# A change to a kernel

A Trainium2 kernel in raw Bass. Each change is traced through the code before it is run; then its result is given, and at the end why.

## The inputs

From the reference program:

~~~python
kernel_name = 'mk_macaron_d1_jaxref_r8_4f45bb'
~~~

The reference program's inputs, by name, type and shape:

~~~text
L0_attn_x: float32 [8, 1024, 128]
L0_attn_time_decay: float32 [128]
L0_attn_time_first: float32 [128]
L0_attn_time_mix_k: float32 [1, 1, 128]
L0_attn_time_mix_v: float32 [1, 1, 128]
L0_attn_time_mix_r: float32 [1, 1, 128]
L0_attn_Wk: float32 [128, 128]
L0_attn_Wv: float32 [128, 128]
L0_attn_Wr: float32 [128, 128]
L0_attn_Wo: float32 [128, 128]
L0_ffn_Wq: float32 [128, 512]
L0_ffn_Wkv: float32 [128, 1024]
L0_ffn_Ws: float32 [128, 8]
L0_ffn_Wo: float32 [8, 64, 128]
L0_ffn_bo: float32 [8, 128]
~~~

## The kernel

This version passes the check below. Parts that the changes do not touch are left out, as marked.

~~~python
from contextlib import ExitStack
import concourse.bass as bass
from concourse import mybir
F32 = mybir.dt.float32
F32R = mybir.dt.float32r
BF16 = mybir.dt.bfloat16
I32 = mybir.dt.int32
U32 = mybir.dt.uint32
ALU = mybir.AluOpType
ACT = mybir.ActivationFunctionType
AX = mybir.AxisListType
P = 128
NB, T, C = 8, 1024, 128
NT = T // P
H, DH, TOPK = 8, 64, 3
NS = (TOPK * T + H * (P - 1)) // P
SLOTS = NS * P
EPS = 1e-5
NEG_INF = -1e38
SCALE = DH ** -0.5
GATE_CHAIN, WKV_CHAIN = 62, 13
WORK = 6336
AHEAD, SCORED, BEHIND = 3, 2, 2
STATS_STEP, LN_STEP, TURN_STEP, LOGIT_STEP, RANK_STEP, KEY_STEP = 4, 8, 8, 9, 15, NS - SCORED
VALUE_TILES = {-3: (0, 1, 2), -2: (3, 4, 5), -1: (6, 7)}
class Chain:
    def __init__(self, eng, sem, start, passed=None):
        self.eng, self.sem, self.start, self.passed, self.n = eng, sem, start, passed, 0
    def done(self, ins):
        self.n += 1
        ins.then_inc(self.sem, 1)
    def wait(self):
        self.eng.wait_ge(self.sem, self.start + self.n)
        if self.passed is not None:
            self.eng.sem_inc(self.passed, 1)
    def link(self, ins):
        self.done(ins)
        self.wait()
class Tile:
    def __init__(self, t, least, half):
        self.t, self.least, self.par, self.same = t, least, least % 2, half
    def live(self):
        return 0 <= self.least < NS
class Step:
    def __init__(self, s, i=None):
        self.s, self.i = s, i
    def tile(self, c):
        t = self.s + c
        if self.i is None:
            return Tile(t, t, t // 2)
        return Tile(self.i * 2 + t, t, self.i + t // 2)
def pipeline(eng, step, between):
    s = -AHEAD
    for stop, looped in ((10, 0), (14, 1), (16, 0), (26, 1), (NS + BEHIND, 0)):
        if looped:
            with eng.Fori(0, (stop - s) // 2) as i:
                for par in range(2):
                    step(Step(s + par, i))
            s = stop
        while s < stop:
            between(s)
            step(Step(s))
            s += 1
def build(nc, x_in, time_decay, time_first, mix_k, mix_v, mix_r, rk_w, rv_w, rr_w, ro_w,
          q_w, kv_w, s_w, o_w, o_b, out):
    ctx = ExitStack()
    with ctx:
        def sb(name, shape, dt=F32):
            return ctx.enter_context(nc.sbuf_tensor(name, shape, dt))
        def sem(name):
            return ctx.enter_context(nc.semaphore(name))
        x_slots = nc.dram_tensor("x_slots", (2 * SLOTS, C), F32, kind="Internal").ap()
        y_slots = nc.dram_tensor("y_slots", (2 * SLOTS, C), F32, kind="Internal").ap()
        x = sb("x", [P, NB * T])
        A_hi = sb("A_hi", [P, H * T], F32R)
        A_lo = sb("A_lo", [P, H * T], F32R)
        V = sb("V", [P, H, NT, 2, DH], F32R)
        xn = sb("xn", [P, NT * C])
        xT = sb("xT", [P, 1 + T])
        pT = sb("pT", [P, 2, 2, T], F32R)
        V_now = sb("V_now", [P, 2, NT * 2 * DH], F32R)
# ... lines 82 to 84 left out
        GT = sb("GT", [P, H, C])
# ... lines 86 to 90 left out
        ident = sb("ident", [P, P])
# ... lines 92 to 96 left out
        rw_T = sb("rw_T", [P, 4, C])
        cols = sb("cols", [P, 6])
# ... lines 99 to 119 left out
        work = sb("work", [P, WORK])
        at = 0
        def take(*shape):
            nonlocal at
            n = 1
            for d in shape:
                n *= d
            names = "abc"[:len(shape)]
            v = work[:, at:at + n]
            at += n
            if len(shape) > 1:
                v = v.rearrange(f"p ({' '.join(names)}) -> p {' '.join(names)}", **dict(zip(names, shape)))
            return v
# ... lines 133 to 143 left out
        wqT, wkT = take(H, C)[0:DH], take(H, C)[0:DH]
        zeros = take(C)
        rw_raw = take(4, C)
        ones_f, ones_h, iota_f = take(P), take(H, H), take(32 * H // 4 * 4)
        iota_i = iota_f.bitcast(I32)
        assert at <= work.shape[1]
        def area(i, n=T):
            return work[:, i * (T + 2):i * (T + 2) + n]
        S = ctx.enter_context(nc.psum_tensor("S", [P, 2, T], F32))
        TP = ctx.enter_context(nc.psum_tensor("TP", [P, T], F32))
        OB = ctx.enter_context(nc.psum_tensor("OB", [P, 512], F32))
        MB = ctx.enter_context(nc.psum_tensor("MB", [P, 512], F32))
        xT_ps, y_ps, gT_ps = MB[:, 0:128], MB[:, 128:256], MB[0:NT * H, 256:384]
        logit_ps, rank_ps, count_ps = MB[:, 384:448], MB[:, 384:448], MB[:, 448:456]
# ... lines 158 to 162 left out
        stats_made, mv_made, rstd_made, xn_made = sem("stats_made"), sem("mv_made"), sem("rstd_made"), sem("xn_made")
        xn_turned, xT_made = sem("xn_turned"), sem("xT_made")
# ... lines 165 to 173 left out
        v_now_made, o_made, rden_made, oT_made = sem("v_now_made"), sem("o_made"), sem("rden_made"), sem("oT_made")
        oT_half, y_made, y_copied = sem("oT_half"), sem("y_made"), sem("y_copied")
        dense_made, gT_turned, gT_made, b_made, b_added = (sem("dense_made"), sem("gT_turned"), sem("gT_made"),
                                                           sem("b_made"), sem("b_added"))
        y_stored = [sem(f"y_stored{i}") for i in range(2)]
        y_gathered, ffn_done = [sem(f"y_gathered{j}") for j in range(TOPK)], sem("ffn_done")
        mixed, kvr_made, r_exp_made = sem("mixed"), sem("kvr_made"), sem("r_exp_made")
        arg_made, exp_made, rw_made, ro_made, wkv_done = (sem("arg_made"), sem("exp_made"), sem("rw_made"),
                                                          sem("ro_made"), sem("wkv_done"))
        gate_chain, wkv_chain, add_chain, pow_chain = (sem("gate_chain"), sem("wkv_chain"), sem("add_chain"),
                                                       sem("pow_chain"))
        stored = sem("stored")
        passed = sem("passed")
        NCONST = 13
        NLOAD = NB + 6 + 4 + 5
        NDMA = TOPK * NT * 16
        COMBINE = 8
        block = ctx.enter_context(nc.Block())
        V_all = V[:, :, :, :, :].rearrange("p h n a d -> p (h n a d)")
        def head_on(eng, b, t):
            return nc.values_load(head_of[0:1, bass.ds((b % 2) * 32 + t, 1)], engines=[eng.engine], min_val=0, max_val=H - 1,
                                  skip_runtime_bounds_check_because="it counts the heads that start no later than the "
                                  "tile, less one: head 0 always does, and there are H")
        def key_heads(s):
            return range(2 * (s - KEY_STEP), 2 * (s - KEY_STEP) + 2)
        def runs(eng, layer, run):
            with eng.Fori(0, NB - 1) as b:
                run(b, b + layer * NB, True)
            run(NB - 1, NB - 1 + layer * NB, False)
        @block.sync
        def _(sp):
            for b in range(NB):
                sp.dma_start(x[:, b * T:(b + 1) * T].rearrange("p (n c) -> p n c", c=C),
                             x_in[b].rearrange("(n p) c -> p n c", p=P)).then_inc(loaded, 16)
            sp.dma_start(wq_raw, q_w).then_inc(loaded, 16)
            sp.dma_start(wk_raw, kv_w[:, 0:512]).then_inc(loaded, 16)
            sp.dma_start(wv[:, :], kv_w[:, 512:1024]).then_inc(loaded, 16)
            sp.dma_start(ws[:, :], s_w).then_inc(loaded, 16)
            for i in range(2):
                sp.dma_start(wo[i * DH:(i + 1) * DH, :].rearrange("d (h e) -> d h e", h=H),
                             o_w.rearrange("h d e -> d h e")).then_inc(loaded, 16)
            sp.wait_ge(bias_made, 1)
            for n in range(NT):
                sp.dma_start(bias[n * H:(n + 1) * H, n * C:(n + 1) * C], o_b).then_inc(bias_made, 16)
            for i, w in enumerate((rk_w, rv_w, rr_w, ro_w)):
                sp.dma_start(rw_raw[:, i, :], w).then_inc(loaded, 16)
            for i, v in enumerate((time_decay, time_first)):
                sp.dma_start(cols[:, i:i + 1], v.rearrange("(c o) -> c o", o=1)).then_inc(loaded, 16)
            for i, v in enumerate((mix_k, mix_v, mix_r)):
                sp.dma_start(cols[:, 2 + i:3 + i], v.rearrange("a b c -> c (a b)")).then_inc(loaded, 16)
            sp.wait_ge(pool_setup, 1)
            for half in (x_slots[0:SLOTS], x_slots[SLOTS:2 * SLOTS], y_slots[SLOTS:2 * SLOTS]):
                sp.dma_start(half.rearrange("(n p) c -> p n c", p=P),
                             zeros.unsqueeze(1).broadcast_to([P, NS, C])).then_inc(zeroed, 16)
            def load(b, f, a):
                first = (b % 2) * SLOTS
                sp.dma_start(xs[:, a.par, :], x_slots[bass.ds(first + a.t * P, P), :]).then_inc(xs_loaded[a.par], 16)
            def load_first_two(b, f):
                sp.wait_ge(scattered, (f + 1) * NDMA)
                for t in range(2):
                    load(b, f, Tile(t, t, 0))
            def run(b, f, more):
                def step(st):
                    a = st.tile(AHEAD + 1)
                    if a.least >= 2 and a.live():
                        sp.wait_ge(xs_turned, f * NS + a.t - 1)
                        load(b, f, a)
                    if more and st.s == NS:
                        sp.wait_ge(xs_turned, f * NS + NS)
                        load_first_two(b + 1, f + 1)
                    y = st.tile(-BEHIND)
                    if y.live():
                        sp.wait_ge(y_copied, f * NS + y.t + 1)
                        sp.dma_start(y_slots[bass.ds((b % 2) * SLOTS + y.t * P, P), :], y_sb[:, y.par, :]).then_inc(y_stored[y.par], 16)
                pipeline(sp, step, lambda s: None)
            for layer in range(2):
                load_first_two(0, layer * NB)
                runs(sp, layer, run)
            sp.wait_ge(ffn_done, 2 * NB)
            for b in range(NB):
                sp.dma_start(out[b].rearrange("(n p) c -> p n c", p=P),
                             x[:, b * T:(b + 1) * T].rearrange("p (n c) -> p n c", c=C)).then_inc(stored, 16)
            sp.wait_ge(stored, 16 * NB)
        @block.gpsimd
        def _(pool):
# ... lines 259 to 277 left out
            def root(r):
                pool.wait_ge(mv_made, r + 1)
                pool.sem_inc(passed, 1)
                pool.tensor_scalar(rstd[:, 0, :], mv[:, :, 1], EPS, None, ALU.add).then_inc(pow_chain, 1)
                pool.wait_ge(pow_chain, r + 1)
                pool.tensor_tensor(rstd[:, 1, :], rstd[:, 0, :], powr[:, :], ALU.pow).then_inc(rstd_made, 1)
            def gates(b, f):
                ch = Chain(pool, gate_chain, f * GATE_CHAIN, passed)
                low = lower[:, :, :].unsqueeze(1).broadcast_to([P, NT, H, H])
                def total(src, tmp, dst):
                    ch.link(pool.tensor_tensor(tmp[..., 0:4], src[..., 0:4], src[..., 4:8], ALU.add))
                    ch.link(pool.tensor_tensor(tmp[..., 0:2], tmp[..., 0:2], tmp[..., 2:4], ALU.add))
                    ch.link(pool.tensor_tensor(dst, tmp[..., 0:1], tmp[..., 1:2], ALU.add))
                def by_head(i):
                    return small[:, i, :].rearrange("p (n h) -> p n h", h=H)
# ... lines 293 to 344 left out
                assert ch.n == GATE_CHAIN, ch.n
                pool.tensor_scalar(slot_next[:, :, :], slot_f[:, :, :], flip[:, 0:1], None, ALU.add).then_inc(slots_made, 1)
            def prepare(b, f, r):
                root(r)
                gates(b, f)
                pool.wait_ge(slots_made, f + 1)
                pool.sem_inc(passed, 1)
                for j in range(TOPK):
                    for n in range(NT):
                        pool.indirect_dma_start(
                            out=x_slots, out_offset=bass.IndirectOffsetOnAxis(ap=slot_next[:, j, n:n + 1], axis=0),
                            in_=xn[:, n * C:(n + 1) * C], in_offset=None).then_inc(scattered, 16)
            def turn_over(f):
                ch = Chain(pool, add_chain, f * COMBINE)
                ch.done(pool.tensor_copy(slot_now[:, :, :], slot_next[:, :, :]))
                ch.link(pool.tensor_copy(gate_now[:, :, :], gate_next[:, :, :]))
            def combine(b, f):
# ... lines 362 to 366 left out
                def gather(j):
                    for n in range(NT):
                        pool.indirect_dma_start(
                            out=y_got[:, j % 2, n * C:(n + 1) * C], out_offset=None, in_=y_slots,
                            in_offset=bass.IndirectOffsetOnAxis(ap=slot_now[:, j, n:n + 1], axis=0)).then_inc(y_gathered[j], 16)
                gather(0)
                gather(1)
# ... lines 374 to 385 left out
            def ffn(layer):
                f0 = layer * NB
                prepare(0, f0, 2 * layer * NB)
                turn_over(f0)
                def run(b, f, more):
                    if more:
                        prepare(b + 1, f + 1, f + (layer * NB + 1))
                    combine(b, f)
                    if more:
                        turn_over(f + 1)
                runs(pool, layer, run)
            pool.wait_ge(zeroed, 48)
            ffn(0)
            with pool.Fori(0, NB) as b:
                root(b + NB)
            ffn(1)
        @block.scalar
        def _(act):
            act.wait_ge(w_turned, 1)
            act.activation(wqT.rearrange("p h c -> p (h c)"), S[0:DH, 0, :], ACT.Copy).then_inc(w_copied, 1)
            act.activation(wkT.rearrange("p h c -> p (h c)"), S[0:DH, 1, :], ACT.Copy).then_inc(w_copied, 1)
            act.activation(rw_T[:, :, :].rearrange("p a b -> p (a b)"), TP[:, 0:512], ACT.Copy).then_inc(w_copied, 1)
            act.wait_ge(g_made, 1)
            act.activation(GT[:, :, :].rearrange("p h c -> p (h c)"), S[:, 0, :], ACT.Copy, scale=SCALE).then_inc(g_copied, 1)
            act.wait_ge(loaded, 16 * NLOAD)
            act.activation(cols[:, 5:6], cols[:, 0:1], ACT.Exp).then_inc(cols_made, 1)
            def transpose_out(r):
                act.wait_ge(xn_turned, r + 1)
                act.activation(xT[:, 1:1 + T], TP[:, :], ACT.Copy).then_inc(xT_made, 1)
            def gate_exp(f):
                act.wait_ge(logits_made, f + 1)
                act.activation(eg, logit_ps, ACT.Exp, scale=-1.0).then_inc(eg_made, 1)
            def rank_copy(f):
                act.wait_ge(rank_made, f + 1)
                act.activation(ranks_sb[:, :], MB[:, 384:456], ACT.Copy).then_inc(rank_copied, 1)
            def keys(f, heads):
                for h in heads:
                    act.wait_ge(a_made, f * H + (h + 1))
                    act.activation(A_hi[:, h * T:(h + 1) * T], S[:, h % 2, :], ACT.Copy).then_inc(a_hi_made, 1)
            def values(f, tiles):
                for n in tiles:
                    act.wait_ge(v_made, f * NT + (n + 1))
                    act.activation(V[:, :, n, 0, :], TP[:, (n % 2) * 512:(n % 2) * 512 + 512].rearrange("p (h d) -> p h d", h=H),
                                   ACT.Copy).then_inc(v_hi_made, 1)
            def weights_turned_out(f):
                act.wait_ge(gT_turned, f + 1)
                act.activation(gT[:, :], gT_ps, ACT.Copy).then_inc(gT_made, 1)
            def run(layer, b, f, more):
                act.wait_ge(slots_made, f + 1)
                act.sem_inc(passed, 1)
                def step(st):
                    a, e, p, y = (st.tile(c) for c in (AHEAD, 1, 0, -BEHIND))
                    if p.live():
                        for i in range(2):
                            act.wait_ge(p_turned, (f * NS + p.t) * 2 + (i + 1))
                            if p.least >= 2:
                                act.wait_ge(o_made, f * NS + p.t - 1)
                            act.activation(pT_hi[:, p.par, i * 512:(i + 1) * 512], TP[:, i * 512:(i + 1) * 512],
                                           ACT.Copy).then_inc(pT_hi_made, 1)
                    if y.live():
                        act.wait_ge(y_made, f * NS + y.t + 1)
                        act.wait_ge(rden_made, f * NS + y.t + 1)
                        if a.live():
                            act.wait_ge(xs_turned, f * NS + a.t + 1)
                        if more and st.s == LOGIT_STEP:
                            gate_exp(f + 1)
                        if more and st.s == RANK_STEP:
                            rank_copy(f + 1)
                            weights_turned_out(f + 1)
                        if y.least >= 2:
                            act.wait_ge(y_stored[y.par], (f * (16 - y.par) + y.same) * 16)
                        act.activation(y_sb[:, y.par, :], y_ps, ACT.Copy, scale=rden[:, y.par:y.par + 1]).then_inc(y_copied, 1)
                    if a.live():
                        act.wait_ge(xs_turned, f * NS + a.t + 1)
                        if a.least >= 2:
                            act.wait_ge(s_made, f * NS + a.t - 1)
                        act.activation(xs_hi[:, a.par, :], xT_ps, ACT.Copy).then_inc(xs_hi_made, 1)
                    if p.live():
                        in_V = act.snap(head_on(act, b, p.t) * (NT * 2 * DH))
                        act.activation(V_now[:, p.par, :], V_all[:, bass.ds(in_V, NT * 2 * DH)].bitcast(F32),
                                       ACT.Copy).then_inc(v_now_made, 1)
                    if e.live():
                        act.wait_ge(max_made, f * NS + e.t + 1)
                        if e.least >= 2:
                            act.wait_ge(p_turned, (f * NS + e.t) * 2 - 2)
                        act.activation(probs[:, e.par, :], S[:, e.par, :], ACT.Exp, bias=mx[:, e.par:e.par + 1],
                                       accum_out=den[:, bass.ds(e.t, 1)]).then_inc(p_made, 1)
                    if more and st.s == TURN_STEP:
                        transpose_out(f + (layer * NB + 1))
                    if st.s in VALUE_TILES:
                        values(f, VALUE_TILES[st.s])
                    if more and st.s > KEY_STEP:
                        keys(f + 1, key_heads(st.s - 1))
                pipeline(act, step, lambda s: None)
                if more:
                    keys(f + 1, key_heads(NS + BEHIND - 1))
            def ffn(layer):
                f0 = layer * NB
                transpose_out(2 * layer * NB)
                gate_exp(f0)
                rank_copy(f0)
                weights_turned_out(f0)
                keys(f0, range(H))
                runs(act, layer, lambda b, f, more: run(layer, b, f, more))
            ffn(0)
            with act.Fori(0, NB) as b:
                transpose_out(b + NB)
                act.wait_ge(kvr_made, b * 3 + 3)
                act.activation(xT[:, 1:1 + T], TP[:, :], ACT.Exp, scale=-1.0).then_inc(r_exp_made, 1)
                for i, a in enumerate((1, 2, 3, 4)):
                    act.wait_ge(arg_made, b * 4 + (i + 1))
                    act.activation(area(a), area(a), ACT.Exp).then_inc(exp_made, 1)
            ffn(1)
        @block.vector
        def _(dve):
            dve.memset(bias[:, :], 0.0).then_inc(bias_made, 1)
            dve.wait_ge(cols_made, 1)
            dve.wait_ge(consts, NCONST)
            dve.tensor_scalar(cols[:, 5:6], cols[:, 5:6], -1.0, None, ALU.mult).then_inc(cols_made, 1)
            dve.wait_ge(cols_made, 2)
            def norm_stats(b, r):
                for n in range(NT):
                    ins = dve.bn_stats(stats[:, n, :], x[:, bass.ds(b * T + n * C, C)])
                ins.then_inc(stats_made, 1)
                dve.wait_ge(stats_made, r + 1)
                dve.sem_inc(passed, 1)
                for n in range(NT):
                    ins = dve.bn_aggr(mv[:, n, :], stats[:, n, :])
                ins.then_inc(mv_made, 1)
            def norm_apply(b, r):
                dve.wait_ge(rstd_made, r + 1)
                for n in range(NT):
                    ins = dve.tensor_scalar(xn[:, n * C:(n + 1) * C], x[:, bass.ds(b * T + n * C, C)],
                                            mv[:, n, 0:1], rstd[:, 1, n:n + 1], ALU.subtract, ALU.mult)
                ins.then_inc(xn_made, 1)
            def gate_scores(f):
                dve.wait_ge(eg_made, f + 1)
                dve.tensor_scalar(eg, eg, 1.0, None, ALU.add).then_inc(eg1_made, 1)
                dve.wait_ge(eg1_made, f + 1)
                dve.reciprocal(sg.rearrange("p n h -> p (n h)"), eg).then_inc(sg_made, 1)
            def keys(f, heads):
                for h in heads:
                    dve.wait_ge(a_hi_made, f * H + (h + 1))
                    dve.tensor_tensor(A_lo[:, h * T:(h + 1) * T], S[:, h % 2, :],
                                      A_hi[:, h * T:(h + 1) * T].bitcast(F32), ALU.subtract).then_inc(a_lo_made, 1)
            def values(f, tiles):
                for n in tiles:
                    dve.wait_ge(v_hi_made, f * NT + (n + 1))
                    dve.tensor_tensor(V[:, :, n, 1, :], TP[:, (n % 2) * 512:(n % 2) * 512 + 512].rearrange("p (h d) -> p h d", h=H),
                                      V[:, :, n, 0, :].bitcast(F32), ALU.subtract).then_inc(v_lo_made, 1)
            def add_bias(b, f):
                dve.wait_ge(b_made, f + 1)
                xb = x[:, bass.ds(b * T, T)]
                dve.tensor_tensor(xb, TP[:, :], xb, ALU.add).then_inc(b_added, 1)
            def run(layer, b, f, more):
                def step(st):
                    o = st.tile(-BEHIND)
                    if o.live():
                        dve.wait_ge(p_made, f * NS + o.t + 1)
                        if o.least >= 2:
                            dve.wait_ge(y_copied, f * NS + o.t - 1)
                        dve.reciprocal(rden[:, o.par:o.par + 1], den[:, bass.ds(o.t, 1)]).then_inc(rden_made, 1)
                        dve.wait_ge(o_made, f * NS + o.t + 1)
                        dve.tensor_copy(oT[:, o.par, :], o_ps[:, 0:P]).then_inc(oT_half, 1)
                        dve.wait_ge(oT_half, f * NS + o.t + 1)
                        dve.tensor_tensor(oT[:, o.par, :], o_ps[:, P:2 * P], oT[:, o.par, :], ALU.add).then_inc(oT_made, 1)
                    if more and st.s > KEY_STEP:
                        keys(f + 1, key_heads(st.s - 1))
                    p = st.tile(0)
                    if p.live():
                        for i in range(2):
                            part = slice(i * 512, (i + 1) * 512)
                            dve.wait_ge(pT_hi_made, (f * NS + p.t) * 2 + (i + 1))
                            dve.tensor_tensor(pT_lo[:, p.par, part], TP[:, part], pT_hi[:, p.par, part].bitcast(F32),
                                              ALU.subtract).then_inc(pT_lo_made, 1)
                    a = st.tile(AHEAD)
                    if a.live():
                        dve.wait_ge(xs_hi_made, f * NS + a.t + 1)
                        dve.tensor_tensor(xs_lo[:, a.par, :], xT_ps, xs_hi[:, a.par, :].bitcast(F32),
                                          ALU.subtract).then_inc(xs_lo_made, 1)
                    m = st.tile(SCORED)
                    if m.live():
                        dve.wait_ge(s_made, f * NS + m.t + 1)
                        dve.tensor_reduce(mx[:, m.par:m.par + 1], S[:, m.par, :], AX.X, ALU.max, negate=True).then_inc(max_made, 1)
                    if more and st.s == LOGIT_STEP:
                        gate_scores(f + 1)
                    if more and st.s == RANK_STEP:
                        add_bias(b + 1, f + 1)
                    if st.s in VALUE_TILES:
                        values(f, VALUE_TILES[st.s])
                def between(s):
                    if more and s == STATS_STEP:
                        norm_stats(b + 1, f + (layer * NB + 1))
                    if more and s == LN_STEP:
                        dve.wait_ge(scattered, (f + 1) * NDMA)
                        norm_apply(b + 1, f + (layer * NB + 1))
                pipeline(dve, step, between)
                if more:
                    keys(f + 1, key_heads(NS + BEHIND - 1))
            def ffn(layer):
                norm_stats(0, 2 * layer * NB)
                norm_apply(0, 2 * layer * NB)
                gate_scores(layer * NB)
                add_bias(0, layer * NB)
                keys(layer * NB, range(H))
                runs(dve, layer, lambda b, f, more: run(layer, b, f, more))
            def time_mix(b):
                r = b + NB
                norm_stats(b, r)
                norm_apply(b, r)
                ch = Chain(dve, wkv_chain, b * WKV_CHAIN)
                now, last = xT[:, 1:1 + T], xT[:, 0:T]
                dve.wait_ge(xT_made, r + 1)
                ch.link(dve.tensor_tensor(area(0), now, last, ALU.subtract))
                for i in range(3):
                    dve.scalar_tensor_tensor(out=area(1 + i), in0=area(0), scalar=cols[:, 2 + i:3 + i], in1=last,
                                             op0=ALU.mult, op1=ALU.add).then_inc(mixed, 1)
                k, v = S[:, 0, :], S[:, 1, :]
                pp, aa, bb = area(0, T + 1), area(5, T + 1), area(0, T + 1)
                p_new, p_old = pp[:, 1:1 + T], pp[:, 0:T]
                tmp, e_r = xn[:, :], xT[:, 1:1 + T]
                w, u = cols[:, 5:6], cols[:, 1:2]
                dve.wait_ge(kvr_made, b * 3 + 2)
                dve.wait_ge(mixed, b * 3 + 3)
                dve.memset(pp[:, 0:1], NEG_INF)
                dve.memset(aa[:, 0:1], 0.0)
                ch.link(dve.tensor_tensor_scan(p_new, w.broadcast_to([P, T]), k, NEG_INF, ALU.add, ALU.max))
                dve.scalar_tensor_tensor(out=area(1), in0=p_old, scalar=w, in1=p_new,
                                         op0=ALU.add, op1=ALU.subtract).then_inc(arg_made, 1)
                dve.tensor_tensor(area(2), k, p_new, ALU.subtract).then_inc(arg_made, 1)
                ch.link(dve.scalar_tensor_tensor(out=tmp, in0=k, scalar=u, in1=p_old, op0=ALU.add, op1=ALU.max))
                dve.wait_ge(kvr_made, b * 3 + 3)
                dve.tensor_tensor(area(3), p_old, tmp, ALU.subtract).then_inc(arg_made, 1)
                dve.scalar_tensor_tensor(out=area(4), in0=k, scalar=u, in1=tmp,
                                         op0=ALU.add, op1=ALU.subtract).then_inc(arg_made, 1)
                dve.wait_ge(exp_made, b * 4 + 2)
                dve.wait_ge(arg_made, b * 4 + 4)
                dve.memset(bb[:, 0:1], 0.0)
                ch.done(dve.tensor_tensor_scan(bb[:, 1:1 + T], area(1), area(2), 0.0, ALU.mult, ALU.add))
                ch.link(dve.tensor_tensor(tmp, area(2), v, ALU.mult))
                ch.link(dve.tensor_tensor_scan(aa[:, 1:1 + T], area(1), tmp, 0.0, ALU.mult, ALU.add))
                dve.wait_ge(exp_made, b * 4 + 4)
                ch.done(dve.tensor_tensor(area(1), area(3), aa[:, 0:T], ALU.mult))
                ch.done(dve.tensor_tensor(area(2), area(4), v, ALU.mult))
                ch.link(dve.tensor_tensor(tmp, area(3), bb[:, 0:T], ALU.mult))
                ch.done(dve.tensor_tensor(area(1), area(1), area(2), ALU.add))
                ch.link(dve.tensor_tensor(tmp, tmp, area(4), ALU.add))
                dve.wait_ge(r_exp_made, b + 1)
                ch.link(dve.scalar_tensor_tensor(out=tmp, in0=e_r, scalar=1.0, in1=tmp, op0=ALU.add, op1=ALU.mult))
                ch.link(dve.reciprocal(tmp, tmp))
                assert ch.n == WKV_CHAIN, ch.n
                dve.tensor_tensor(area(2), area(1), tmp, ALU.mult).then_inc(rw_made, 1)
                dve.wait_ge(ro_made, b + 1)
                xb = x[:, bass.ds(b * T, T)]
                dve.tensor_tensor(xb, TP[:, :], xb, ALU.add).then_inc(wkv_done, 1)
                dve.wait_ge(wkv_done, b + 1)
            dve.wait_ge(cols_made, 2)
            dve.wait_ge(loaded, 16 * NLOAD)
            dve.wait_ge(zeroed, 48)
            dve.wait_ge(g_copied, 1)
            ffn(0)
            dve.wait_ge(ffn_done, NB)
            with dve.Fori(0, NB) as b:
                time_mix(b)
            ffn(1)
        @block.tensor
        def _(pe):
            pe.wait_ge(loaded, 16 * NLOAD)
            pe.wait_ge(consts, NCONST)
            for i, w in enumerate((wq_raw, wk_raw)):
# ... lines 656 to 665 left out
            pe.wait_ge(bias_made, 1 + NT * 16)
            def turn(r):
                pe.wait_ge(xn_made, r + 1)
                for n in range(NT):
                    ins = pe.transpose(TP[:, n * P:(n + 1) * P], xn[:, n * C:(n + 1) * C], ident[:, :])
                ins.then_inc(xn_turned, 1)
            def xT_tile(n):
                return xT[:, 1 + n * P:1 + (n + 1) * P]
            def logits(f):
                for n in range(NT):
                    ins = pe.matmul(logit_ps[:, n * H:(n + 1) * H], xT_tile(n), ws[:, :], start=True, stop=True)
                ins.then_inc(logits_made, 1)
            def ranks(f):
                pe.wait_ge(dense_made, f + 1)
                pe.sem_inc(passed, 1)
                pe.transpose(gT_ps, dense[:, :], ident[:, :]).then_inc(gT_turned, 1)
                pe.wait_ge(mask_made, f + 1)
                m = mask_b[:, :, :].rearrange("p n h -> p (n h)")
# ... lines 684 to 690 left out
            def biases(f):
                pe.wait_ge(gT_made, f + 1)
                for i in range(2):
                    ins = pe.matmul(TP[:, i * 512:(i + 1) * 512], gT[:, :], bias[:, i * 512:(i + 1) * 512], start=True, stop=True)
                ins.then_inc(b_made, 1)
            def keys(f, heads):
                for h in heads:
                    if h >= 2:
                        pe.wait_ge(a_lo_made, f * H + (h - 1))
                    for i in range(2):
                        ins = pe.matmul(S[:, h % 2, i * 512:(i + 1) * 512], GT[:, h, :],
                                        xT[:, 1 + i * 512:1 + (i + 1) * 512], start=True, stop=True)
                    ins.then_inc(a_made, 1)
            def values(f, tiles):
                for n in tiles:
                    if n >= 2:
                        pe.wait_ge(v_lo_made, f * NT + (n - 1))
                    pe.matmul(TP[:, (n % 2) * 512:(n % 2) * 512 + 512], xT_tile(n), wv[:, :],
                              start=True, stop=True).then_inc(v_made, 1)
            def run(layer, b, f, more):
                r = f + (layer * NB + 1)
                pe.wait_ge(slots_made, f + 1)
                pe.sem_inc(passed, 1)
                def step(st):
                    a, q, p, o, y = (st.tile(c) for c in (AHEAD, SCORED, 0, -1, -BEHIND))
# ... lines 716 to 743 left out
                    if y.live():
                        pe.matmul(y_ps, oT[:, y.par, :], wo[:, bass.ds(in_wo, C)], start=True, stop=True).then_inc(y_made, 1)
                    if a.live():
                        pe.wait_ge(xs_loaded[a.par], (f * (16 - a.par) + a.same + 1) * 16)
                        pe.transpose(xT_ps, xs[:, a.par, :], ident[:, :]).then_inc(xs_turned, 1)
                    if q.live():
                        pe.wait_ge(xs_lo_made, f * NS + q.t + 1)
# ... lines 751 to 759 left out
                    if o.live():
                        pe.wait_ge(pT_lo_made, (f * NS + o.t) * 2 + 2)
                        pe.wait_ge(v_now_made, f * NS + o.t + 1)
                        if o.least >= 1:
                            pe.wait_ge(oT_made, f * NS + o.t)
# ... lines 765 to 781 left out
            def ffn(layer):
                f0, r0 = layer * NB, 2 * layer * NB
                turn(r0)
                pe.wait_ge(xT_made, r0 + 1)
                logits(f0)
                pe.wait_ge(eg_made, f0 + 1)
                ranks(f0)
                pe.wait_ge(rank_copied, f0 + 1)
                biases(f0)
                pe.wait_ge(b_added, f0 + 1)
                keys(f0, range(H))
                runs(pe, layer, lambda b, f, more: run(layer, b, f, more))
            ffn(0)
            with pe.Fori(0, NB) as b:
                turn(b + NB)
                for i, dst in enumerate((S[:, 0, :], S[:, 1, :], TP[:, :])):
                    pe.wait_ge(mixed, b * 3 + (i + 1))
                    for c in range(2):
                        ins = pe.matmul(dst[:, c * 512:(c + 1) * 512], rw_T[:, i, :], area(1 + i)[:, c * 512:(c + 1) * 512],
                                        start=True, stop=True)
                    ins.then_inc(kvr_made, 1)
                pe.wait_ge(rw_made, b + 1)
                for n in range(NT):
                    ins = pe.matmul(TP[:, n * C:(n + 1) * C], area(2)[:, n * P:(n + 1) * P], rw_T[:, 3, :],
                                    start=True, stop=True)
                ins.then_inc(ro_made, 1)
                pe.wait_ge(wkv_done, b + 1)
            ffn(1)
_INS = ['L0_attn_x', 'L0_attn_time_decay', 'L0_attn_time_first', 'L0_attn_time_mix_k', 'L0_attn_time_mix_v',
        'L0_attn_time_mix_r', 'L0_attn_Wk', 'L0_attn_Wv', 'L0_attn_Wr', 'L0_attn_Wo', 'L0_ffn_Wq', 'L0_ffn_Wkv',
        'L0_ffn_Ws', 'L0_ffn_Wo', 'L0_ffn_bo']
_OUTS = [((8, 1024, 128), 'float32')]
def kernel(**inputs):
# ... lines 815 to 820 left out
    for name in _INS:
        a = _np.ascontiguousarray(inputs[name])
        arrays[f"in_{name}_dram"] = a
        args.append(nc.dram_tensor(f"in_{name}_dram", a.shape, _mybir.dt.from_np(a.dtype), kind="ExternalInput").ap())
    for i, (shape, dtype) in enumerate(_OUTS):
        dt = _mybir.dt.from_np(_np.dtype(dtype))
        args.append(nc.dram_tensor(f"out_{i}_dram", shape, dt, kind="ExternalOutput").ap())
# ... lines 828 to 832 left out
~~~

## The check

Each version is built for the chip and then run in the instruction-level simulator with its race detector on. The run must end, and the outputs must be finite and agree with the reference within bounds. A version can fail by a data race, a semaphore race, a deadlock, NaN or inf, wrong values, a read of memory that it has not written, or a refusal by the build. The simulator fills memory that was never written with NaN and refuses most reads of bytes that still belong to an earlier tile.

## Change 1, to the kernel above

~~~diff
--- before.py
+++ after.py
@@ -18,7 +18,7 @@
 EPS = 1e-5
 NEG_INF = -1e38
 SCALE = DH ** -0.5
-GATE_CHAIN, WKV_CHAIN = 62, 13
+GATE_CHAIN, WKV_CHAIN = 62, 7
 WORK = 6336
 AHEAD, SCORED, BEHIND = 3, 2, 2
 STATS_STEP, LN_STEP, TURN_STEP, LOGIT_STEP, RANK_STEP, KEY_STEP = 4, 8, 8, 9, 15, NS - SCORED
@@ -72,6 +72,15 @@
         x_slots = nc.dram_tensor("x_slots", (2 * SLOTS, C), F32, kind="Internal").ap()
         y_slots = nc.dram_tensor("y_slots", (2 * SLOTS, C), F32, kind="Internal").ap()
         x = sb("x", [P, NB * T])
+        with ExitStack() as early:
+            def lent(name, n):
+                return early.enter_context(nc.sbuf_tensor(name, [P, n], F32))
+            k, v, e_r = lent("k", T), lent("v", T), lent("e_r", T)
+            pp, aa, bb = lent("pp", T + 1), lent("aa", T + 1), lent("bb", T + 1)
+            old_w, new_w, old_u, new_u = lent("old_w", T), lent("new_w", T), lent("old_u", T), lent("new_u", T)
+            p_out, kv_w_new, kv_u_new, den_u, rw = (lent("p_out", T), lent("kv_w_new", T), lent("kv_u_new", T),
+                                                  lent("den_u", T), lent("rw", T))
+            w_now, w_last = lent("w_now", 3 * C), lent("w_last", 3 * C)
         A_hi = sb("A_hi", [P, H * T], F32R)
         A_lo = sb("A_lo", [P, H * T], F32R)
         V = sb("V", [P, H, NT, 2, DH], F32R)
@@ -147,8 +156,6 @@
         ones_f, ones_h, iota_f = take(P), take(H, H), take(32 * H // 4 * 4)
         iota_i = iota_f.bitcast(I32)
         assert at <= work.shape[1]
-        def area(i, n=T):
-            return work[:, i * (T + 2):i * (T + 2) + n]
         S = ctx.enter_context(nc.psum_tensor("S", [P, 2, T], F32))
         TP = ctx.enter_context(nc.psum_tensor("TP", [P, T], F32))
         OB = ctx.enter_context(nc.psum_tensor("OB", [P, 512], F32))
@@ -177,9 +184,11 @@
                                                            sem("b_made"), sem("b_added"))
         y_stored = [sem(f"y_stored{i}") for i in range(2)]
         y_gathered, ffn_done = [sem(f"y_gathered{j}") for j in range(TOPK)], sem("ffn_done")
-        mixed, kvr_made, r_exp_made = sem("mixed"), sem("kvr_made"), sem("r_exp_made")
-        arg_made, exp_made, rw_made, ro_made, wkv_done = (sem("arg_made"), sem("exp_made"), sem("rw_made"),
-                                                          sem("ro_made"), sem("wkv_done"))
+        mix_made, kvr_made, kvr_copied = sem("mix_made"), sem("kvr_made"), sem("kvr_copied")
+        p_scanned, p_out_made = sem("p_scanned"), sem("p_out_made")
+        arg_made, arg_made_p, exp_made = sem("arg_made"), sem("arg_made_p"), sem("exp_made")
+        kv_made, div_made, rw_made, ro_made, wkv_done = (sem("kv_made"), sem("div_made"), sem("rw_made"),
+                                                         sem("ro_made"), sem("wkv_done"))
         gate_chain, wkv_chain, add_chain, pow_chain = (sem("gate_chain"), sem("wkv_chain"), sem("add_chain"),
                                                        sem("pow_chain"))
         stored = sem("stored")
@@ -396,8 +405,21 @@
                 runs(pool, layer, run)
             pool.wait_ge(zeroed, 48)
             ffn(0)
-            with pool.Fori(0, NB) as b:
-                root(b + NB)
+            root(NB)
+            def time_mix(b, more):
+                if more:
+                    root(b + (NB + 1))
+                pool.wait_ge(p_scanned, b + 1)
+                pool.tensor_tensor(new_w[:, :], k[:, :], pp[:, 1:1 + T], ALU.subtract).then_inc(arg_made_p, 1)
+                pool.wait_ge(p_out_made, b + 1)
+                pool.tensor_tensor(old_u[:, :], pp[:, 0:T], p_out[:, :], ALU.subtract).then_inc(arg_made_p, 1)
+                pool.wait_ge(exp_made, b * 4 + 2)
+                pool.tensor_tensor(kv_w_new[:, :], new_w[:, :], v[:, :], ALU.mult).then_inc(kv_made, 1)
+                pool.wait_ge(exp_made, b * 4 + 4)
+                pool.tensor_tensor(kv_u_new[:, :], new_u[:, :], v[:, :], ALU.mult).then_inc(kv_made, 1)
+            with pool.Fori(0, NB - 1) as b:
+                time_mix(b, True)
+            time_mix(NB - 1, False)
             ffn(1)
         @block.scalar
         def _(act):
@@ -435,6 +457,8 @@
                 act.sem_inc(passed, 1)
                 def step(st):
                     a, e, p, y = (st.tile(c) for c in (AHEAD, 1, 0, -BEHIND))
+                    if more and st.s > KEY_STEP:
+                        keys(f + 1, key_heads(st.s - 1))
                     if p.live():
                         for i in range(2):
                             act.wait_ge(p_turned, (f * NS + p.t) * 2 + (i + 1))
@@ -460,22 +484,20 @@
                         if a.least >= 2:
                             act.wait_ge(s_made, f * NS + a.t - 1)
                         act.activation(xs_hi[:, a.par, :], xT_ps, ACT.Copy).then_inc(xs_hi_made, 1)
-                    if p.live():
-                        in_V = act.snap(head_on(act, b, p.t) * (NT * 2 * DH))
-                        act.activation(V_now[:, p.par, :], V_all[:, bass.ds(in_V, NT * 2 * DH)].bitcast(F32),
-                                       ACT.Copy).then_inc(v_now_made, 1)
                     if e.live():
                         act.wait_ge(max_made, f * NS + e.t + 1)
                         if e.least >= 2:
                             act.wait_ge(p_turned, (f * NS + e.t) * 2 - 2)
                         act.activation(probs[:, e.par, :], S[:, e.par, :], ACT.Exp, bias=mx[:, e.par:e.par + 1],
                                        accum_out=den[:, bass.ds(e.t, 1)]).then_inc(p_made, 1)
+                    if p.live():
+                        in_V = act.snap(head_on(act, b, p.t) * (NT * 2 * DH))
+                        act.activation(V_now[:, p.par, :], V_all[:, bass.ds(in_V, NT * 2 * DH)].bitcast(F32),
+                                       ACT.Copy).then_inc(v_now_made, 1)
                     if more and st.s == TURN_STEP:
                         transpose_out(f + (layer * NB + 1))
                     if st.s in VALUE_TILES:
                         values(f, VALUE_TILES[st.s])
-                    if more and st.s > KEY_STEP:
-                        keys(f + 1, key_heads(st.s - 1))
                 pipeline(act, step, lambda s: None)
                 if more:
                     keys(f + 1, key_heads(NS + BEHIND - 1))
@@ -488,13 +510,33 @@
                 keys(f0, range(H))
                 runs(act, layer, lambda b, f, more: run(layer, b, f, more))
             ffn(0)
-            with act.Fori(0, NB) as b:
-                transpose_out(b + NB)
+            def front(b):
+                act.wait_ge(xn_turned, b + (NB + 1))
+                act.activation(xT[:, 1:1 + 512], OB[:, :], ACT.Copy)
+                act.activation(xT[:, 513:1 + T], MB[:, :], ACT.Copy).then_inc(xT_made, 1)
+            def copy_kvr(b, first):
+                act.wait_ge(kvr_made, b * 3 + 1)
+                act.activation(k[:, :], S[:, 0, :], ACT.Copy).then_inc(kvr_copied, 1)
+                act.wait_ge(kvr_made, b * 3 + 2)
+                if not first:
+                    act.wait_ge(kv_made, b * 2)
+                act.activation(v[:, :], S[:, 1, :], ACT.Copy).then_inc(kvr_copied, 1)
                 act.wait_ge(kvr_made, b * 3 + 3)
-                act.activation(xT[:, 1:1 + T], TP[:, :], ACT.Exp, scale=-1.0).then_inc(r_exp_made, 1)
-                for i, a in enumerate((1, 2, 3, 4)):
-                    act.wait_ge(arg_made, b * 4 + (i + 1))
-                    act.activation(area(a), area(a), ACT.Exp).then_inc(exp_made, 1)
+                if not first:
+                    act.wait_ge(div_made, b + 0)
+                act.activation(e_r[:, :], TP[:, :], ACT.Exp, scale=-1.0).then_inc(kvr_copied, 1)
+            def time_mix(b, more):
+                for to, made, n in ((old_w, arg_made, 1), (new_w, arg_made_p, 1), (new_u, arg_made, 2), (old_u, arg_made_p, 2)):
+                    act.wait_ge(made, b * 2 + n)
+                    act.activation(to[:, :], to[:, :], ACT.Exp).then_inc(exp_made, 1)
+                if more:
+                    front(b + 1)
+                    copy_kvr(b + 1, False)
+            front(0)
+            copy_kvr(0, True)
+            with act.Fori(0, NB - 1) as b:
+                time_mix(b, True)
+            time_mix(NB - 1, False)
             ffn(1)
         @block.vector
         def _(dve):
@@ -589,64 +631,73 @@
                 add_bias(0, layer * NB)
                 keys(layer * NB, range(H))
                 runs(dve, layer, lambda b, f, more: run(layer, b, f, more))
-            def time_mix(b):
-                r = b + NB
-                norm_stats(b, r)
-                norm_apply(b, r)
+            def mix_weights():
+                for i in range(3):
+                    now, last = w_now[:, i * C:(i + 1) * C], w_last[:, i * C:(i + 1) * C]
+                    dve.tensor_scalar(now, rw_T[:, i, :], cols[:, 2 + i:3 + i], None, ALU.mult).then_inc(mix_made, 1)
+                    dve.wait_ge(mix_made, 2 * i + 1)
+                    dve.tensor_tensor(last, rw_T[:, i, :], now, ALU.subtract).then_inc(mix_made, 1)
+                dve.memset(pp[:, 0:1], NEG_INF).then_inc(mix_made, 1)
+                dve.memset(aa[:, 0:1], 0.0).then_inc(mix_made, 1)
+                dve.memset(bb[:, 0:1], 0.0).then_inc(mix_made, 1)
+                dve.wait_ge(mix_made, 9)
+            def add_out(b):
+                dve.wait_ge(ro_made, b + 1)
+                for i, bank in enumerate((OB, MB)):
+                    xb = x[:, bass.ds(b * T + i * 512, 512)]
+                    ins = dve.tensor_tensor(xb, bank[:, :], xb, ALU.add)
+                ins.then_inc(wkv_done, 1)
+            def time_mix(b, first, more):
+                if more:
+                    norm_stats(b + 1, b + (NB + 1))
                 ch = Chain(dve, wkv_chain, b * WKV_CHAIN)
-                now, last = xT[:, 1:1 + T], xT[:, 0:T]
-                dve.wait_ge(xT_made, r + 1)
-                ch.link(dve.tensor_tensor(area(0), now, last, ALU.subtract))
-                for i in range(3):
-                    dve.scalar_tensor_tensor(out=area(1 + i), in0=area(0), scalar=cols[:, 2 + i:3 + i], in1=last,
-                                             op0=ALU.mult, op1=ALU.add).then_inc(mixed, 1)
-                k, v = S[:, 0, :], S[:, 1, :]
-                pp, aa, bb = area(0, T + 1), area(5, T + 1), area(0, T + 1)
                 p_new, p_old = pp[:, 1:1 + T], pp[:, 0:T]
-                tmp, e_r = xn[:, :], xT[:, 1:1 + T]
                 w, u = cols[:, 5:6], cols[:, 1:2]
-                dve.wait_ge(kvr_made, b * 3 + 2)
-                dve.wait_ge(mixed, b * 3 + 3)
-                dve.memset(pp[:, 0:1], NEG_INF)
-                dve.memset(aa[:, 0:1], 0.0)
-                ch.link(dve.tensor_tensor_scan(p_new, w.broadcast_to([P, T]), k, NEG_INF, ALU.add, ALU.max))
-                dve.scalar_tensor_tensor(out=area(1), in0=p_old, scalar=w, in1=p_new,
+                dve.wait_ge(kvr_copied, b * 3 + 1)
+                dve.tensor_tensor_scan(p_new, w.broadcast_to([P, T]), k[:, :], NEG_INF, ALU.add, ALU.max).then_inc(p_scanned, 1)
+                dve.wait_ge(p_scanned, b + 1)
+                dve.scalar_tensor_tensor(out=old_w[:, :], in0=p_old, scalar=w, in1=p_new,
                                          op0=ALU.add, op1=ALU.subtract).then_inc(arg_made, 1)
-                dve.tensor_tensor(area(2), k, p_new, ALU.subtract).then_inc(arg_made, 1)
-                ch.link(dve.scalar_tensor_tensor(out=tmp, in0=k, scalar=u, in1=p_old, op0=ALU.add, op1=ALU.max))
-                dve.wait_ge(kvr_made, b * 3 + 3)
-                dve.tensor_tensor(area(3), p_old, tmp, ALU.subtract).then_inc(arg_made, 1)
-                dve.scalar_tensor_tensor(out=area(4), in0=k, scalar=u, in1=tmp,
+                dve.scalar_tensor_tensor(out=p_out[:, :], in0=k[:, :], scalar=u, in1=p_old,
+                                         op0=ALU.add, op1=ALU.max).then_inc(p_out_made, 1)
+                dve.wait_ge(p_out_made, b + 1)
+                dve.scalar_tensor_tensor(out=new_u[:, :], in0=k[:, :], scalar=u, in1=p_out[:, :],
                                          op0=ALU.add, op1=ALU.subtract).then_inc(arg_made, 1)
+                if not first:
+                    add_out(b - 1)
+                if more:
+                    norm_apply(b + 1, b + (NB + 1))
                 dve.wait_ge(exp_made, b * 4 + 2)
-                dve.wait_ge(arg_made, b * 4 + 4)
-                dve.memset(bb[:, 0:1], 0.0)
-                ch.done(dve.tensor_tensor_scan(bb[:, 1:1 + T], area(1), area(2), 0.0, ALU.mult, ALU.add))
-                ch.link(dve.tensor_tensor(tmp, area(2), v, ALU.mult))
-                ch.link(dve.tensor_tensor_scan(aa[:, 1:1 + T], area(1), tmp, 0.0, ALU.mult, ALU.add))
+                ch.done(dve.tensor_tensor_scan(bb[:, 1:1 + T], old_w[:, :], new_w[:, :], 0.0, ALU.mult, ALU.add))
+                dve.wait_ge(kv_made, b * 2 + 1)
+                ch.link(dve.tensor_tensor_scan(aa[:, 1:1 + T], old_w[:, :], kv_w_new[:, :], 0.0, ALU.mult, ALU.add))
                 dve.wait_ge(exp_made, b * 4 + 4)
-                ch.done(dve.tensor_tensor(area(1), area(3), aa[:, 0:T], ALU.mult))
-                ch.done(dve.tensor_tensor(area(2), area(4), v, ALU.mult))
-                ch.link(dve.tensor_tensor(tmp, area(3), bb[:, 0:T], ALU.mult))
-                ch.done(dve.tensor_tensor(area(1), area(1), area(2), ALU.add))
-                ch.link(dve.tensor_tensor(tmp, tmp, area(4), ALU.add))
-                dve.wait_ge(r_exp_made, b + 1)
-                ch.link(dve.scalar_tensor_tensor(out=tmp, in0=e_r, scalar=1.0, in1=tmp, op0=ALU.add, op1=ALU.mult))
-                ch.link(dve.reciprocal(tmp, tmp))
+                ch.link(dve.tensor_tensor(bb[:, 0:T], old_u[:, :], bb[:, 0:T], ALU.mult))
+                ch.done(dve.tensor_tensor(aa[:, 0:T], old_u[:, :], aa[:, 0:T], ALU.mult))
+                ch.link(dve.tensor_tensor(den_u[:, :], bb[:, 0:T], new_u[:, :], ALU.add))
+                dve.wait_ge(kvr_copied, b * 3 + 3)
+                dve.scalar_tensor_tensor(out=p_out[:, :], in0=e_r[:, :], scalar=1.0, in1=den_u[:, :],
+                                         op0=ALU.add, op1=ALU.mult).then_inc(div_made, 1)
+                dve.wait_ge(kv_made, b * 2 + 2)
+                ch.done(dve.tensor_tensor(kv_u_new[:, :], aa[:, 0:T], kv_u_new[:, :], ALU.add))
+                dve.wait_ge(div_made, b + 1)
+                ch.link(dve.reciprocal(p_out[:, :], p_out[:, :]))
                 assert ch.n == WKV_CHAIN, ch.n
-                dve.tensor_tensor(area(2), area(1), tmp, ALU.mult).then_inc(rw_made, 1)
-                dve.wait_ge(ro_made, b + 1)
-                xb = x[:, bass.ds(b * T, T)]
-                dve.tensor_tensor(xb, TP[:, :], xb, ALU.add).then_inc(wkv_done, 1)
-                dve.wait_ge(wkv_done, b + 1)
+                dve.tensor_tensor(rw[:, :], kv_u_new[:, :], p_out[:, :], ALU.mult).then_inc(rw_made, 1)
             dve.wait_ge(cols_made, 2)
             dve.wait_ge(loaded, 16 * NLOAD)
             dve.wait_ge(zeroed, 48)
             dve.wait_ge(g_copied, 1)
             ffn(0)
             dve.wait_ge(ffn_done, NB)
-            with dve.Fori(0, NB) as b:
-                time_mix(b)
+            mix_weights()
+            norm_stats(0, NB)
+            norm_apply(0, NB)
+            time_mix(0, True, True)
+            with dve.Fori(1, NB - 1) as b:
+                time_mix(b, False, True)
+            time_mix(NB - 1, False, False)
+            add_out(NB - 1)
             ffn(1)
         @block.tensor
         def _(pe):
@@ -792,20 +843,36 @@
                 keys(f0, range(H))
                 runs(pe, layer, lambda b, f, more: run(layer, b, f, more))
             ffn(0)
-            with pe.Fori(0, NB) as b:
-                turn(b + NB)
+            def front(b, first):
+                pe.wait_ge(xn_made, b + (NB + 1))
+                for n in range(NT):
+                    bank = (OB, MB)[n // 4]
+                    ins = pe.transpose(bank[:, (n % 4) * P:(n % 4 + 1) * P], xn[:, n * C:(n + 1) * C], ident[:, :])
+                ins.then_inc(xn_turned, 1)
+                pe.wait_ge(xT_made, b + (NB + 1))
                 for i, dst in enumerate((S[:, 0, :], S[:, 1, :], TP[:, :])):
-                    pe.wait_ge(mixed, b * 3 + (i + 1))
+                    if not first:
+                        pe.wait_ge(kvr_copied, b * 3 + (i - 2))
                     for c in range(2):
-                        ins = pe.matmul(dst[:, c * 512:(c + 1) * 512], rw_T[:, i, :], area(1 + i)[:, c * 512:(c + 1) * 512],
-                                        start=True, stop=True)
+                        pe.matmul(dst[:, c * 512:(c + 1) * 512], w_now[:, i * C:(i + 1) * C],
+                                  xT[:, 1 + c * 512:1 + (c + 1) * 512], start=True, stop=False)
+                        ins = pe.matmul(dst[:, c * 512:(c + 1) * 512], w_last[:, i * C:(i + 1) * C],
+                                        xT[:, c * 512:(c + 1) * 512], start=False, stop=True)
                     ins.then_inc(kvr_made, 1)
+            def out_rows(b):
                 pe.wait_ge(rw_made, b + 1)
                 for n in range(NT):
-                    ins = pe.matmul(TP[:, n * C:(n + 1) * C], area(2)[:, n * P:(n + 1) * P], rw_T[:, 3, :],
+                    bank = (OB, MB)[n // 4]
+                    ins = pe.matmul(bank[:, (n % 4) * C:(n % 4 + 1) * C], rw[:, n * P:(n + 1) * P], rw_T[:, 3, :],
                                     start=True, stop=True)
                 ins.then_inc(ro_made, 1)
-                pe.wait_ge(wkv_done, b + 1)
+            pe.wait_ge(mix_made, 9)
+            front(0, True)
+            with pe.Fori(0, NB - 1) as b:
+                front(b + 1, False)
+                out_rows(b)
+            out_rows(NB - 1)
+            pe.wait_ge(wkv_done, NB)
             ffn(1)
 _INS = ['L0_attn_x', 'L0_attn_time_decay', 'L0_attn_time_first', 'L0_attn_time_mix_k', 'L0_attn_time_mix_v',
         'L0_attn_time_mix_r', 'L0_attn_Wk', 'L0_attn_Wv', 'L0_attn_Wr', 'L0_attn_Wo', 'L0_ffn_Wq', 'L0_ffn_Wkv',
~~~

### Trace

1. Diff in order.
- `WKV_CHAIN` goes 13 to 7.
- Lent buffers (`k`, `v`, `e_r`, `pp`, `aa`, `bb`, four exponent buffers, five result buffers, `w_now`, `w_last`) are allocated and released before `A_hi`. `area` goes.
- Semaphores are renamed and added.
- Pool gets `root` one batch ahead and four products.
- In the scalar FFN step, `keys` moves first and the `V_now` copy moves behind the exponential.
- Scalar time mix becomes `front`, `copy_kvr`, four exps.
- Vector gets `mix_weights`, `add_out`, a new `time_mix`.
- PE uses `OB`/`MB` for transposes and output rows, and runs `front(b + 1)` before `out_rows(b)`.

2. Lent bytes: twelve T buffers 49152, three T+1 buffers 12300, weights 3072, total 64524. `A_hi` and `A_lo` take 65536, so stack reuse of the freed addresses puts the lent buffers over those, adding no peak. Do live A data meet them? Vector writes first, after `dve.wait_ge(ffn_done, NB)`, behind the last combine, which follows the y rows and hence the score matmuls. PE, scalar and Pool touch them only after vector signals. On return, PE passes `wkv_done, NB` before layer 1's `keys`, whose `a_made` gates A writes. `out_rows(7)` read `rw` before that. Separated both ways.

3. Is each new name written before it is read? `mix_weights` raises `mix_made` twice per weight: waits at 1, 3, 5, total 6, plus three memsets gives 9, matching both waits. `pp`, `aa`, `bb` column 0 are set there once. `xT` column 0 was already read as `last[0]`, and the new code writes only from column 1.

4. The in-place `bb[:, 0:T]` and `aa[:, 0:T]` multiplies overwrite column 0, which the next batch needs as 0. There `old_u` = exp(-1e38 - p_out) = 0, and 0 times 0 stays 0. `pp[:, 0:1]` is never overwritten. The initial state survives all eight batches.

5. Algebra: `w_now` = W·mix by input channel and `w_last` = W - `w_now`; the two matmuls give W(mix·now + (1-mix)·last), equal to the old expression. Flags are `start=True` then `start=False` in one bank with no other group between. The Trainium skill's PSUM page says the first clears the bits and the next accumulates.

6. Chain: bb scan 1, aa scan 2 (wait 2), bb product 3 (wait 3), aa product 4, `den_u` 5 (wait 5), sum 6, reciprocal 7 (wait 7). The assertion holds. Each same-engine dependency is waited for: scans before products, 5 before `div_made`, `div_made` before the reciprocal, 7 before `rw`. `p_scanned` and `p_out_made` cover the earlier ones.

7. Exponentials: the scalar order is old_w, new_w, new_u, old_u. At b=0 the waits are arg 1, argp 1, arg 2, argp 2; at b=3 they are 7, 7, 8, 8. Vector's first arg is old_w and second new_u; Pool's are new_w and old_u. `exp_made` 4b+2 and 4b+4 therefore name the right buffers.

8. Can a next-batch write overtake a reader?
- `k`: scalar has passed `arg_made` 2b+2 and `arg_made_p` 2b+2.
- `v`: `copy_kvr(b+1)` waits `kv_made` 2(b+1), after both Pool products.
- `e_r`: waits `div_made` b+1.
- `pp` and `p_out`: Pool's two reads precede `exp_made` 4b+4, which vector waited on, including before `p_out` is reused as divisor.
- `new_u`: Pool's read is covered by `kv_made` 2b+2.
- `new_w`, `old_u`, `kv_w_new`, `kv_u_new`: vector's old uses precede its next `p_scanned` or arg increments, which Pool reaches directly or through exp.
- `rw`: `add_out(b)` waits `ro_made` b+1 before the next `rw`.

9. PSUM. `front(b+1)` writes `OB`/`MB` after `xn_made` b+NB+2; vector's `norm_apply(b+1)` follows `add_out(b-1)`, so the old read is over. `out_rows(b)` follows PE's `xT_made` wait, so scalar's copy is over. For S and TP, `kvr_copied` with b+1 substituted gives 3b+1, 3b+2, 3b+3: the copy of each respective region. S uses four banks, TP two, OB and MB one each, so reading one region while PE fills the next meets different banks. `add_out` has one PSUM input.

10. `xn` and `xT`: vector passes `kvr_copied` 3b+1, behind PE's transposes of batch b, before rewriting `xn`. Scalar passes `kvr_made` 3b+3 before rewriting `xT`. `rstd` is rewritten after `mv_made`, raised by vector after the old `norm_apply`.

11. Could the rotation lock? At b=0: vector makes stats 1 and Pool's `root(9)` answers; vector scans after `front(0)` and `copy_kvr(0, True)`; Pool and scalar make four exps without needing `front(1)`. Vector normalizes 1, PE turns it, scalar copies after its exps, and vector meanwhile finishes `rw` 1, so `out_rows(0)` runs. At b=3, `add_out(2)` needs `out_rows(2)`, PE's preceding trip, which needs only `rw_made` 3. At b=7 no front is required; `out_rows(7)` and `add_out(7)` close with `wkv_done` 8. Roots number 8 to 15 and `xT_made` reaches 16, so layer 1's 17 is fresh.

12. FFN reorder: NS = 4088//128 = 31, KEY_STEP 29. Scalar keys run at 30, 31, 32 for heads 0-5, then 6-7 after the loop. Does moving them earlier lock? Scalar needs `a_made`; vector's share comes after its o section, which at step 30 uses `p_made` 29 and `o_made` 29, not scalar's step-30 output. PE's call site is left out (716-743, 765-781); the s-1 indexing fits production in the preceding step, but that cannot be read. The A reads end at tile 30, scored at step 28.

13. `V_now` later: PE's o stage for tile t is in step t+1. The exponential ahead of the copy at step s needs scores of s+1, made in PE step s-1, so it does not await this copy. Buffer reuse remains guarded by the `o_made` wait in the first p block.

14. Same-engine read of `x` without the old `wkv_done` wait: layer 1's `norm_stats(0)` reads x[0], written by `add_out(0)` in `time_mix(1)`. Later `xn_made` passes through PE and scalar back to vector's `kvr_copied` wait, so that write has completed. x[7] is read only at layer 1's b=6, after many such returns.

15. Operands: Pool touches only SBUF. Vector inputs all start at partition 0. Output groups fit their banks. `Fori(1, NB - 1)` gives `(b-1)*T` from 0 and `b+1` up to 7, in bounds.

16. Nothing found fails. The riskiest new access is PE's early `front(b + 1)` into `OB`/`MB`, closed by `pe.wait_ge(xn_made, b + (NB + 1))` because `add_out(b - 1)` precedes `norm_apply`. What remains uncertain is the hidden PE call site and any hidden use of `area` or a reused name. The forecast is a pass.

Verdict before the run: it passes the check (chance of passing: 85 in 100).

### Result

The version passed the check.

## Why change 1 passed

A near version failed with a data race:

~~~text
RaceCondition: Single-core race (core 0)
WRITE(num) without proper synchronization with prior op READ(num) which is DVE instruction #2149, but this WRITE is only synchronized with DVE instructions through #2148.
Prior Instruction I-8543 : DVE TensorScalarPtr wait:S[kvr_copied]>=3 out=[dt.float32@p_out_set:[[1024, 128], [1, 1024]]] in=[dt.float32@e_r_set:[[1024, 128], [1, 1024]], 1, dt.float32@num_set:[[1024, 128], [1, 1024]]] op0=AluOpType.add reverse0=False op1=AluOpType.mult reverse1=False apply_transpose=False is_tensor_scalar_addr=False is_scalar_tensor_tensor=True is_tensor_tensor_scan=False negate_second_output=False  update:S[div_made]++1
[cut]
~~~

From that version to this one:

~~~diff
--- before.py
+++ after.py
@@ -79,6 +79,6 @@
             pp, aa, bb = lent("pp", T + 1), lent("aa", T + 1), lent("bb", T + 1)
             old_w, new_w, old_u, new_u = lent("old_w", T), lent("new_w", T), lent("old_u", T), lent("new_u", T)
-            p_out, kv_w_new, kv_u_new, num, rw = (lent("p_out", T), lent("kv_w_new", T), lent("kv_u_new", T),
-                                                  lent("num", T), lent("rw", T))
+            p_out, kv_w_new, kv_u_new, den_u, rw = (lent("p_out", T), lent("kv_w_new", T), lent("kv_u_new", T),
+                                                  lent("den_u", T), lent("rw", T))
             w_now, w_last = lent("w_now", 3 * C), lent("w_last", 3 * C)
         A_hi = sb("A_hi", [P, H * T], F32R)
@@ -675,14 +675,14 @@
                 ch.link(dve.tensor_tensor(bb[:, 0:T], old_u[:, :], bb[:, 0:T], ALU.mult))
                 ch.done(dve.tensor_tensor(aa[:, 0:T], old_u[:, :], aa[:, 0:T], ALU.mult))
-                ch.link(dve.tensor_tensor(num[:, :], bb[:, 0:T], new_u[:, :], ALU.add))
+                ch.link(dve.tensor_tensor(den_u[:, :], bb[:, 0:T], new_u[:, :], ALU.add))
                 dve.wait_ge(kvr_copied, b * 3 + 3)
-                dve.scalar_tensor_tensor(out=p_out[:, :], in0=e_r[:, :], scalar=1.0, in1=num[:, :],
+                dve.scalar_tensor_tensor(out=p_out[:, :], in0=e_r[:, :], scalar=1.0, in1=den_u[:, :],
                                          op0=ALU.add, op1=ALU.mult).then_inc(div_made, 1)
                 dve.wait_ge(kv_made, b * 2 + 2)
-                ch.done(dve.tensor_tensor(num[:, :], aa[:, 0:T], kv_u_new[:, :], ALU.add))
+                ch.done(dve.tensor_tensor(kv_u_new[:, :], aa[:, 0:T], kv_u_new[:, :], ALU.add))
                 dve.wait_ge(div_made, b + 1)
                 ch.link(dve.reciprocal(p_out[:, :], p_out[:, :]))
                 assert ch.n == WKV_CHAIN, ch.n
-                dve.tensor_tensor(rw[:, :], num[:, :], p_out[:, :], ALU.mult).then_inc(rw_made, 1)
+                dve.tensor_tensor(rw[:, :], kv_u_new[:, :], p_out[:, :], ALU.mult).then_inc(rw_made, 1)
             dve.wait_ge(cols_made, 2)
             dve.wait_ge(loaded, 16 * NLOAD)
~~~

The easiest place to break is the end of the vector `time_mix`, where the product that raises `div_made` is followed by the numerator sum before any `div_made` wait. In the near version the product read `num` and the sum wrote `num`. Between them stood only `dve.wait_ge(kv_made, b * 2 + 2)`, a Pool count that says nothing of the product.

The message names that product as the reader: wait `S[kvr_copied]>=3`, input `num_set`, update `S[div_made]++1`, so batch 0. The WRITE was synchronized only through #2148, one short of #2149. The writing instruction is cut; it is likely the sum.

Here the product reads `den_u` and the sum writes `kv_u_new[:, :]`. The last earlier access to `kv_u_new` is Pool's write, which `kv_made` 2b+2 covers, and `aa` is covered by the chain wait at 5. `div_made` b+1 is waited for before the reciprocal, so also before the next batch writes `den_u`. The `rw` product follows the chain wait at 7. Pool rewrites `kv_u_new` for batch b+1 only after `exp_made` 4b+8, which needs a vector `arg_made` issued after that product.

The deciding rule comes from the message: between two vector compute instructions, a write must be synchronized past the earlier reader, even on one engine.

The trace in hindsight. The forecast was right. Step 6 comes nearest: it counts the chain to 7 and places `div_made` before the reciprocal. It never tests the sum's write against the product's read, and step 8's list leaves out `den_u`, so the near fault's pair was not examined. Step 14 is false in "x[7] is read only at layer 1's b=6": the closing output DMA also reads `x[:, b * T:(b + 1) * T]` for b=7, after `ffn_done`. Step 1 miscounts in "four products": Pool gets two subtractions and two products. Step 11 is too narrow in "which needs only rw_made 3": `out_rows(2)` itself waits only for that, but `front(3, False)` stands before it in the same trip and waits for `xn_made`, `xT_made` and `kvr_copied`, which do arrive. Steps 12 and 13 rest partly on left-out PE lines; the pass settles, for the simulator, the open doubt about the hidden `keys` call and any hidden use of `area`. No chip run was made.

To carry over. When a scratch buffer takes a second value within one vector sequence, check that a wait covers the last reader of its first value, even when that reader is on the same engine. A wait on another engine's count does not cover it unless that count follows the read.
